# A change to a kernel

A Trainium2 kernel in raw Bass. Each change is traced through the code before it is run; then its result is given, and at the end why.

## The inputs

The reference program's inputs, by name, type and shape:

~~~text
L0_attn_x: float32 [2, 1024, 256]
L0_attn_Wq: float32 [256, 256]
L0_attn_Wk: float32 [256, 256]
L0_attn_Wv: float32 [256, 256]
L0_attn_Wo: float32 [256, 256]
L0_ffn_router_w: float32 [256, 16]
L0_ffn_W1: float32 [16, 256, 512]
L0_ffn_W2: float32 [16, 512, 256]
L1_attn_Wq_down: float32 [256, 48]
L1_attn_q_norm_w: float32 [48]
L1_attn_Wq_up: float32 [48, 2048]
L1_attn_Wq_rope: float32 [256, 1024]
L1_attn_Wkv_down: float32 [256, 64]
L1_attn_kv_norm_w: float32 [64]
L1_attn_Wk_up: float32 [64, 2048]
L1_attn_Wv_up: float32 [64, 2048]
L1_attn_Wk_rope: float32 [256, 1024]
L1_attn_Wout: float32 [2048, 256]
L1_ffn_base_w: float32 [256, 256]
L1_ffn_base_b: float32 [256]
L1_ffn_router_w: float32 [8, 256]
L1_ffn_router_b: float32 [8]
L1_ffn_lora_A: float32 [8, 256, 16]
L1_ffn_lora_B: float32 [8, 16, 256]
~~~

## The kernel

This version passes the check below. Parts that the changes do not touch are left out, as marked.

~~~python
from contextlib import ExitStack
import numpy as np
import concourse.bass as bass
from concourse import mybir
F32 = mybir.dt.float32
F32R = mybir.dt.float32r
I32 = mybir.dt.int32
U32 = mybir.dt.uint32
ALU = mybir.AluOpType
ACT = mybir.ActivationFunctionType
AX_X = mybir.AxisListType.X
AX_XY = mybir.AxisListType.XY
P = 128
BATCH, SEQ, D = 2, 1024, 256
NT = BATCH * SEQ // P
TB = SEQ // P
KD = D // P
LN_EPS = 1e-5
NE, FF, TOP = 16, 512, 2
# ... lines 20 to 27 stand in the diff
NG0 = H0 // HG
VW = 32
H1, RD, HD1, DQL, DKVL = 16, 64, 128, 48, 64
NP1 = H1 // 2
NLAT = DQL + DKVL
LEAST = -3.0e38
MLA_SCALE = float(HD1 + RD) ** -0.5
# ... lines 35 to 41 stand in the diff
C_FLOOR = C_EPS + 2
C_CNT = C_FLOOR + 1
C_END = C_CNT + TB
class Sem:
    def __init__(self, handle, each, rep, pool_dma):
        self.handle, self.base = handle, each * rep + (0 if pool_dma else 1)
    def at(self, n):
        return self.base + n
def bcast(ap, axis, n):
    ap = ap.unsqueeze(axis)
    shape = list(ap.shape)
    shape[axis] = n
    return ap.to_broadcast(shape)
class Core:
# ... lines 56 to 59 left out
    def sb(self, ctx, name, shape, dt=F32):
        return ctx.enter_context(self.nc.sbuf_tensor(name, shape, dt))
    def sem(self, name, each=0, rep=0, pool_dma=False):
        if name not in self.handles:
            self.handles[name] = self.ctx.enter_context(self.nc.semaphore(name))
            if not pool_dma:
                self.fresh.append(self.handles[name])
        return Sem(self.handles[name], each, rep, pool_dma)
    def credit(self, sp):
        for handle in self.fresh:
# ... lines 70 to 73 left out
def norm_stats_dve(dve, g, s_mv):
    for t in range(NT):
        dve.bn_aggr(g.MV[:, t, :], g.ST[:, t, :]).then_inc(s_mv.handle, 1)
def norm_sd_act(act, g, s_mv, s_sd):
    act.wait_ge(s_mv.handle, s_mv.at(NT))
    act.activation(g.SD[:, :], g.MV[:, :, 1], ACT.Sqrt, bias=g.C[:, C_EPS:C_EPS + 1]).then_inc(s_sd.handle, NB4)
def norm_rs_dve(dve, g, s_sd, s_rs):
    dve.wait_ge(s_sd.handle, s_sd.at(NB4))
    dve.reciprocal(g.RS[:, :], g.SD[:, :]).then_inc(s_rs.handle, NB4)
    dve.wait_ge(s_rs.handle, s_rs.at(NB4))
def part_sd_act(act, g, s_mv, s_sd, n):
    tiles = slice(n * NT // NB4, (n + 1) * NT // NB4)
    act.wait_ge(s_mv.handle, s_mv.at((n + 1) * NT // NB4))
    act.activation(g.SD[:, tiles], g.MV[:, tiles, 1], ACT.Sqrt, bias=g.C[:, C_EPS:C_EPS + 1]).then_inc(s_sd.handle, 1)
def part_rs_dve(dve, g, s_sd, s_rs, n):
    tiles = slice(n * NT // NB4, (n + 1) * NT // NB4)
    dve.wait_ge(s_sd.handle, s_sd.at(n + 1))
    dve.reciprocal(g.RS[:, tiles], g.SD[:, tiles]).then_inc(s_rs.handle, 1)
# ... lines 92 to 113 stand in the diff
    def __init__(self, g, rep):
        S = lambda name, each, **kind: g.sem("moe_" + name, each, rep, **kind)
        self.g = g
        self.s_yd = S("expert_out_stored", 16 * NTILE, pool_dma=True)
        self.s_in = [S(f"sums_loaded{n}", 32) for n in range(self.NG)]
        self.s_first, self.s_second, self.s_stats = S("first_added", NT), S("second_added", NT), S("row_stats", NT)
        self.rep = rep
# ... lines 121 to 123 left out
    def load(self, sp, groups):
        rows = lambda k: self.g.YG[k * NT * P:(k + 1) * NT * P, :].rearrange("(p t) d -> p t d", t=NT)
        sp.wait_ge(self.s_yd.handle, self.s_yd.at(16 * NTILE))
        for n in groups:
            tiles = slice(n * self.PER, (n + 1) * self.PER)
            ring = slice(n % 2 * self.PER, (n % 2 + 1) * self.PER)
            if n >= 2:
                sp.wait_ge(self.s_second.handle, self.s_second.at((n - 1) * self.PER))
            sp.dma_start(self.Y1[:, tiles, :], rows(0)[:, tiles, :]).then_inc(self.s_in[n].handle, 16)
            sp.dma_start(self.Y2[:, ring, :], rows(1)[:, tiles, :]).then_inc(self.s_in[n].handle, 16)
    def add(self, dve, q, s_mv):
        g = self.g
        tiles = range(2 * q, 2 * q + 2)
        dve.wait_ge(self.s_in[q // 2].handle, self.s_in[q // 2].at(32))
        for t in tiles:
            dve.scalar_tensor_tensor(g.X[:, t, :], self.Y1[:, t, :], g.GH[:, 0, t:t + 1], g.X[:, t, :], ALU.mult, ALU.add).then_inc(self.s_first.handle, 1)
        for t in tiles:
            dve.wait_ge(self.s_first.handle, self.s_first.at(t + 1))
            dve.scalar_tensor_tensor(g.X[:, t, :], self.Y2[:, t % (NT // 2), :], g.GH[:, 1, t:t + 1], g.X[:, t, :], ALU.mult, ALU.add).then_inc(self.s_second.handle, 1)
        for t in tiles:
            dve.wait_ge(self.s_second.handle, self.s_second.at(t + 1))
            dve.bn_stats(g.ST[:, t, :], g.X[:, t, :]).then_inc(self.s_stats.handle, 1)
# ... lines 146 to 155 stand in the diff
    s_max, s_idx = S("top_values", NT), S("top_experts", NT)
# ... lines 157 to 180 stand in the diff
        I8 = sb("I8", [P, NT, 8], U32)
        IF = sb("IF", [P, NT, 8])
        OH = sb("OH", [P, 2, NT, NE])
# ... lines 184 to 244 stand in the diff
                def then_wait(ins):
# ... lines 246 to 258 stand in the diff
                        dve.max(M8[:, t, :], LG[:, t, :]).then_inc(s_max.handle, 1)
                    for t in range(BT * b, BT * (b + 1)):
                        dve.wait_ge(s_max.handle, s_max.at(t + 1))
# ... lines 262 to 270 stand in the diff
                    if b == 0:
                        dve.tensor_reduce(MS[:, 1, :], by_expert, AX_X, ALU.add).then_inc(s_sum.handle, 1)
                    else:
# ... lines 274 to 303 stand in the diff
                pad = NE // 2
                then_wait(dve.tensor_copy(TP[:, 0, pad:], TE[:, :]))
                src, dist = 0, 1
# ... lines 307 to 326 stand in the diff
                then_wait(dve.tensor_scalar(GA[:, :], GR[:, :], 0.5, None, ALU.mult))
                then_wait(dve.tensor_tensor(GB[:, :], GA[:, :], GE[:, :], ALU.mult))
                then_wait(dve.tensor_tensor(LO[:, :], IF[:, :, 0], IF[:, :, 1], ALU.is_lt))
                then_wait(dve.tensor_scalar(HI[:, :], LO[:, :], -1.0, 1.0, ALU.mult, ALU.add))
                then_wait(dve.tensor_tensor(PT[:, 0, :, 0], GA[:, :], LO[:, :], ALU.mult))
                then_wait(dve.tensor_tensor(PT[:, 0, :, 1], GB[:, :], HI[:, :], ALU.mult))
                then_wait(dve.tensor_tensor(PT[:, 1, :, 0], GA[:, :], HI[:, :], ALU.mult))
# ... lines 334 to 349 stand in the diff
                        dve.wait_ge(s_y.handle, s_y.at(2 * i))
                        dve.tensor_copy(HT[:, u], bank(4 + u)[:, :].rearrange("p (k s) -> p k s", s=P)).then_inc(s_thc.handle, 1)
                    for u in range(2):
# ... lines 353 to 360 stand in the diff
                for t in range(NT):
                    act.wait_ge(s_xtp.handle, s_xtp.at(t + 1))
                    if t >= BT:
                        act.wait_ge(s_lgp.handle, s_lgp.at(t - BT + 1))
                    act.copy(XT[:, t % BT], bank(t % 2)[:, 0:KD * P].rearrange("p (k s) -> p k s", s=P)).then_inc(s_xtc.handle, 1)
                    if t % BT == BT - 1:
# ... lines 367 to 374 stand in the diff
                with act.Fori(0, NTILE // 2) as i:
                    for u in range(2):
                        act.wait_ge(s_h.handle, s_h.at(2 * i + u + 1))
                        act.wait_ge(s_thp.handle, s_thp.at(2 * i))
                        act.activation(HS[:, u, :], bank(2 + u)[:, :], ACT.Silu).then_inc(s_hs.handle, 1)
                    for u in range(2):
                        act.wait_ge(s_y.handle, s_y.at(2 * i + u + 1))
                        act.wait_ge(s_yf.handle, s_yf.at(i))
                        act.copy(YS[:, u, :], bank(6 + u)[:, 0:D]).then_inc(s_yc.handle, 1)
            @block.tensor
# ... lines 385 to 391 stand in the diff
                    if t % BT == 0 and b >= 2:
                        pe.wait_ge(s_lgc.handle, s_lgc.at(b - 1))
                    for k in range(KD):
                        ins = pe.matmul(bank(2 + b % 2)[:, t % BT * NE:(t % BT + 1) * NE], XT[:, t % BT, k, :], RW[:, k, :], start=(k == 0), stop=(k == KD - 1))
                    ins.then_inc(s_lgp.handle, 1)
                def batch(b):
                    for t in range(BT * b, BT * (b + 1)):
                        pe.wait_ge(s_xn.handle, s_xn.at(t + 1))
# ... lines 400 to 407 left out
                def ranks(b):
                    pe.wait_ge(s_msk.handle, s_msk.at(b + 1))
                    if b:
                        pe.wait_ge(s_sum.handle, s_sum.at(b))
                    if b >= 2:
                        pe.wait_ge(s_pos.handle, s_pos.at(b - 1))
                    out = bank(4 + b % 2)[:, 0:BT * NE].rearrange("p (t e) -> p t e", e=NE)
                    pe.matmul(out, tri, MK[:, BT * b:BT * (b + 1), :], start=True, stop=False)
                    if b:
                        pe.matmul(out, one, bcast(MS[:, b, :], 1, BT), start=False, stop=False)
                    for a in range(BT - 1):
                        ins = pe.matmul(out[:, a + 1:BT, :], one, bcast(MK[:, BT * b + a, :], 1, BT - 1 - a), start=False, stop=(a == BT - 2))
                    ins.then_inc(s_cnt.handle, 1)
# ... lines 421 to 431 stand in the diff
                def slots_t(u, j, loads):
                    pe.wait_ge(s_xs[u].handle, s_xs[u].at(16 * loads))
                    for k in range(KD):
                        ins = pe.transpose(bank(u)[:, k * P:(k + 1) * P], XS[:, u, k * P:(k + 1) * P], ident)
                    ins.then_inc(s_tap.handle, 1)
                slots_t(0, 0, 1)
                slots_t(1, 1, 1)
                with pe.Fori(0, NTILE // 2) as i:
# ... lines 440 to 454 left out
                    for u in range(2):
                        pe.wait_ge(s_thc.handle, s_thc.at(2 * i + u + 1))
                        pe.wait_ge(s_yc.handle, s_yc.at(2 * i))
                        for k in range(KF):
                            ins = pe.matmul(bank(6 + u)[:, 0:D], HT[:, u, k, :], W2[:, experts[u], k, :], start=(k == 0), stop=(k == KF - 1))
# ... lines 460 to 483 stand in the diff
    s_mv, s_sd, s_rs = norm_sems(g, 1)
    s_xn, s_xtp, s_xtc, s_vp, s_vc = S("xn_tile"), S("xnT_in_psum"), S("xnT_copied"), S("values_in_psum"), S("values_copied")
    s_suf, s_lp, s_lc = S("later_tiles"), S("later_in_psum"), S("later_copied")
# ... lines 487 to 492 left out
    HB = SEQ // 2
# ... lines 494 to 538 left out
    with ExitStack() as ctx:
        sb = lambda name, shape, dt=F32: g.sb(ctx, "att_" + name, shape, dt)
        WQK, WV, WO = sb("Wqk", [P, KD, NG0, P]), sb("Wv", [P, KD, D]), sb("Wo", [P, KD, D])
        XNS, XT = sb("XNS", [P, 2, D]), sb("XT", [P, KD, BATCH * SEQ])
        VV, VS, LV = sb("VV", [P, NT, H0 * VW]), sb("VS", [P, TB - 2, D]), sb("LV", [P, TB, D])
        QT, KT = sb("QT", [P, 2, HG, SEQ], F32R), sb("KT", [P, 2, 2, SEQ], F32R)
        SH, SL = sb("SH", [P, SEQ]), sb("SL", [P, SEQ])
        PT, OT = sb("PT", [P, 2, HG, HB]), sb("OT", [P, HB])
# ... lines 547 to 553 left out
        bank, banks = g.bank, g.banks
        ident = g.C[:, C_ID:C_ID + P]
        one = g.C[:, C_ONE:C_ONE + P]
# ... lines 557 to 570 left out
        with nc.Block() as block:
# ... lines 572 to 592 left out
            def _(pool):
# ... lines 594 to 626 left out
                def out_rows(G, q):
# ... lines 628 to 828 left out
            def _(act):
# ... lines 830 to 884 left out
                ones = lambda n: bcast(one, 1, n)
# ... lines 886 to 926 left out
            def _(dve):
# ... lines 928 to 941 left out
                def low(G, half, src):
# ... lines 943 to 1033 left out
def lora_stage(nc, g, dram, rep, ahead=None):
    S = lambda name, each: g.sem("lora_" + name, each, rep)
    s_w = S("weights", 64)
    s_mv, s_sd, s_rs = norm_sems(g, 3 + 2 * rep)
    s_xn, s_xtp, s_xtc = S("xn_tile", NT), S("xnT_in_psum", NT), S("xnT_copied", NT)
# ... lines 1039 to 1042 left out
    NR = 4
    HT = NT // 2
    with ExitStack() as ctx:
        sb = lambda name, shape, dt=F32: g.sb(ctx, f"lora{rep}_{name}", shape, dt)
        WB, WL, BL, BI = sb("Wbase", [P, KD, D]), sb("Wlora", [P, KD, NL]), sb("B", [P, D]), sb("biases", [P, D + LE])
        XN, XT, HB = sb("XN", [P, NR, D]), sb("XT", [P, NT, KD, P]), sb("HB", [P, D])
        ML, LG = sb("ML", [P, NT, NL]), sb("LG", [P, NT, LE])
        MX, SH, EX, SM, RC, PB = sb("MX", [P, NT]), sb("SH", [P, NT, LE]), sb("EX", [P, NT, LE]), sb("SM", [P, NT]), sb("RC", [P, NT]), sb("PB", [P, NT, LE])
        M8, I8, IF = sb("M8", [P, NT, 8]), sb("I8", [P, NT, 8], U32), sb("IF", [P, NT, 8])
        OH, G1, G2, TS, TR, GT = sb("OH", [P, 2, NT, LE]), sb("G1", [P, NT, LE]), sb("G2", [P, NT, LE]), sb("TS", [P, NT]), sb("TR", [P, NT]), sb("GT", [P, NT, LE])
        GM, MT = sb("GM", [P, NR, LE * LR]), sb("MT", [P, NR, P])
        sums = g.sums.buffers(ctx) if ahead else None
        bank = g.bank
        ident = g.C[:, C_ID:C_ID + P]
        with nc.Block() as block:
# ... lines 1058 to 1196 left out
            def _(dve):
# ... lines 1198 to 1217 left out
                def then_wait(ins):
                    n[0] += 1
                    ins.then_inc(s_step.handle, 1)
                    dve.wait_ge(s_step.handle, s_step.at(n[0]))
                def routed(h):
                    ts = slice(h * HT, (h + 1) * HT)
                    dve.wait_ge(s_mid.handle, s_mid.at((h + 1) * HT))
                    then_wait(dve.tensor_tensor(LG[:, ts, :], ML[:, ts, LE * LR:NL], bcast(BI[:, D:D + LE], 1, HT), ALU.add))
                    then_wait(dve.tensor_reduce(MX[:, ts], LG[:, ts, :], AX_X, ALU.max))
                    then_wait(dve.tensor_tensor(SH[:, ts, :], LG[:, ts, :], bcast(MX[:, ts], 2, LE), ALU.subtract))
                    dve.wait_ge(s_e.handle, s_e.at(h + 1))
                    then_wait(dve.tensor_reduce(SM[:, ts], EX[:, ts, :], AX_X, ALU.add))
                    then_wait(dve.reciprocal(RC[:, ts], SM[:, ts]))
                    then_wait(dve.tensor_tensor(PB[:, ts, :], EX[:, ts, :], bcast(RC[:, ts], 2, LE), ALU.mult))
                    for t in range(h * HT, (h + 1) * HT):
                        dve.max(M8[:, t, :], PB[:, t, :]).then_inc(s_max.handle, 1)
                    for t in range(h * HT, (h + 1) * HT):
                        dve.wait_ge(s_max.handle, s_max.at(t + 1))
                        dve.max_index(I8[:, t, :], M8[:, t, :], PB[:, t, :]).then_inc(s_idx.handle, 1)
                    dve.wait_ge(s_idx.handle, s_idx.at((h + 1) * HT))
                    then_wait(dve.tensor_copy(IF[:, ts, :], I8[:, ts, :]))
                    iota = bcast(g.C[:, C_IOTA:C_IOTA + LE], 1, HT)
                    for k in range(2):
                        then_wait(dve.tensor_tensor(OH[:, k, ts], iota, bcast(IF[:, ts, k], 2, LE), ALU.is_equal))
                    then_wait(dve.tensor_tensor(G1[:, ts, :], OH[:, 0, ts], bcast(M8[:, ts, 0], 2, LE), ALU.mult))
                    then_wait(dve.tensor_tensor(G2[:, ts, :], OH[:, 1, ts], bcast(M8[:, ts, 1], 2, LE), ALU.mult))
                    then_wait(dve.tensor_tensor(SH[:, ts, :], G1[:, ts, :], G2[:, ts, :], ALU.add))
                    then_wait(dve.tensor_tensor(TS[:, ts], M8[:, ts, 0], M8[:, ts, 1], ALU.add))
                    then_wait(dve.reciprocal(TR[:, ts], TS[:, ts]))
                    then_wait(dve.tensor_scalar(TS[:, ts], TR[:, ts], LORA_SCALE, None, ALU.mult))
                    then_wait(dve.tensor_tensor(GT[:, ts, :], SH[:, ts, :], bcast(TS[:, ts], 2, LE), ALU.mult))
# ... lines 1249 to 1275 left out
class LatentWeights:
    def __init__(self, nc, g, ctx, up):
        S = lambda name: g.sem("mla_" + name)
        self.s_w, self.s_w2, self.s_gk = S("weights"), S("up_weights"), S("key_map_zeroed")
        self.s_abp, self.s_abc, self.s_wdl = S("absorbed_in_psum"), S("absorbed_copied"), S("down_low")
        self.s_wp, self.s_wh, self.s_wl = S("pair_weights"), S("pair_weights_high"), S("pair_weights_low")
        sb = lambda name, shape, dt=F32: g.sb(ctx, "mla_" + name, shape, dt)
# ... lines 1283 to 1288 left out
        self.GH, self.GL = sb("GH", [DKVL, P], F32R), sb("GL", [DKVL, P], F32R)
        self.WQT, self.WKT, self.WVT = (g.sb(up, "mla_" + n, [P, H1, m]) for n, m in (("WqT", DQL), ("WkT", DKVL), ("WvT", DKVL)))
        self.WOU, self.WD = g.sb(up, "mla_Wout", [P, H1, D]), g.sb(up, "mla_Wdown", [P, KD, NLAT])
def mla_stage(nc, g, dram, up):
    S = lambda name: g.sem("mla_" + name)
    s_fill, s_made = S("rows_filled"), S("filled")
    s_mv, s_sd, s_rs = norm_sems(g, 4)
    s_xn, s_xtp, s_xth, s_xtl = S("xn_tile"), S("xnT_in_psum"), S("xnT_high"), S("xnT_low")
# ... lines 1297 to 1308 left out
    HB = SEQ // 2
# ... lines 1310 to 1312 left out
    A, B, C = 0, 1, 7
# ... lines 1314 to 1330 left out
    with ExitStack() as ctx:
        sb = lambda name, shape, dt=F32: g.sb(ctx, "mla_" + name, shape, dt)
        WN, WDH, WDL, RO = up.WN, up.WDH, up.WDL, up.RO
        GK, UV, WP, WH, WL, GH, GL = up.GK, up.UV, up.WP, up.WH, up.WL, up.GH, up.GL
        bank, banks = g.bank, g.banks
        ident = g.C[:, C_ID:C_ID + P]
        one = g.C[:, C_ONE:C_ONE + DKVL]
# ... lines 1338 to 1343 left out
        SH, SL = sb("SH", [P, 3, HB]), sb("SL", [P, 3, HB])
        PT, PS = sb("PT", [P, 3, 2 * HB]), sb("PS", [P, 2 * HB])
        OT = sb("OT", [P, HB])
# ... lines 1347 to 1366 left out
        with nc.Block() as block:
# ... lines 1368 to 1763 left out
            def _(dve):
# ... lines 1765 to 1767 left out
                for b in range(BATCH):
# ... lines 1769 to 1941 left out
                    for i in range(TB):
                        if b + 1 < BATCH:
                            if i == TB - 3:
                                block_max(after, 0)
# ... lines 1946 to 1952 stand in the diff
            g.credit(sp)
            sp.dma_start(out.rearrange("b (t p) d -> p (b t) d", p=P), g.X[:, :, :]).then_inc(s_out.handle, 16)
            sp.wait_ge(s_out.handle, s_out.at(16))
def macaron_program(nc, dram, out, stages="mamlLl"):
    with ExitStack() as ctx:
        g = Core(nc, ctx)
        g.X = g.sb(ctx, "X", [P, NT, D])
        g.C = g.sb(ctx, "C", [P, C_END])
        g.ST = g.sb(ctx, "ST", [P, NT, 6])
        g.MV = g.sb(ctx, "MV", [P, NT, 2])
# ... lines 1963 to 1981 stand in the diff
            attention_stage(nc, g, dram)
        if stages.count("m") > 1:
            experts(1)
        with ExitStack() as held:
            with ExitStack() as up:
# ... lines 1987 to 1992 left out
def shape_constants():
# ... lines 1994 to 2006 left out
    cos, sin = np.cos(ang).astype(np.float32), np.sin(ang).astype(np.float32)
    rope = np.stack([np.tile(cos.T, (4, 1)), np.tile(sin.T, (4, 1))], 1)
    return c, np.ascontiguousarray(rope)
def lay_out(a):
    f = np.ascontiguousarray
# ... lines 2012 to 2017 stand in the diff
    heads = lambda w: w.reshape(D, NG0, HG // 2, 2, DH0).transpose(0, 1, 3, 4, 2).reshape(D, NG0, HG * DH0)
    r["Wqk"] = f(chunks(np.concatenate([heads(a["L0_attn_Wq"]), heads(a["L0_attn_Wk"])], 2).reshape(D, -1)).reshape(P, KD, NG0, P))
# ... lines 2020 to 2036 left out
def kernel(**inputs):
# ... lines 2038 to 2040 left out
    arrays, dram = {}, {}
    for name, a in lay_out({k: np.asarray(v) for k, v in inputs.items()}).items():
        arrays[f"in_{name}_dram"] = a
        dram[name] = nc.dram_tensor(f"in_{name}_dram", a.shape, F32, kind="ExternalInput").ap()
# ... lines 2045 to 2048 left out
~~~

## The check

Each version is built for the chip and then run in the instruction-level simulator with its race detector on. The run must end, and the outputs must be finite and agree with the reference within bounds. A version can fail by a data race, a semaphore race, a deadlock, NaN or inf, wrong values, a read of memory that it has not written, or a refusal by the build. The simulator fills memory that was never written with NaN and refuses most reads of bytes that still belong to an earlier tile. The race detector takes semaphore waits and drains, with what follows from them, as order. Queue order serves between TensorE's matmuls and transposes, except in the row-tile case below; on another engine it does not order a compute instruction's write after an earlier compute instruction's read, whatever the distance. It also counts as data races, when nothing orders them, two engines on one PSUM bank and 32-partition quadrant, reads included; two matmuls from different row tiles of one tiling mode into one bank and quadrant; and two Pool instructions in which different Q7 cores both read or both write the same 16 partitions, the cores being counted from each operand's start partition. A wait on an engine's compute instruction covers its earlier compute instructions. Most reads of SBUF or PSUM bytes last written under another tensor's name are refused, padding included.

## Change 1, to the kernel above

~~~diff
--- before.py
+++ after.py
@@ -20,8 +20,6 @@
 KF = FF // P
 NTILE = 48
 assert NTILE >= NT * TOP + NE - 1 and NTILE % 2 == 0
-ROWS = NT * P + P
-DX = D + 2
 NB4 = 4
 H0, DH0 = 16, 16
 HG = 4
@@ -35,7 +33,7 @@
 RMS_EPS = 1e-6
 LE, LR = 8, 16
 LORA_SCALE = 2.0
-MOE_STEPS = 58
+MOE_STEPS = 84
 LORA_STEPS = 32
 C_ID, C_ONE, C_TRI, C_LOW, C_IOTA, C_TILE = 0, 128, 256, 384, 512, 528
 C_EPS = C_TILE + NTILE + 2
@@ -92,22 +90,26 @@
     dve.wait_ge(s_rs.handle, s_rs.at(n + 1))
 def normalize(dve, g, out, t):
     return dve.tensor_scalar(out, g.X[:, t, :], g.MV[:, t, 0:1], g.RS[:, bass.ds(t, 1)], ALU.subtract, ALU.mult)
-def load_stage(nc, g, dram):
-    s_in = g.sem("x_moved", 16, 0)
+def load_stage(nc, g, dram, expert_loads):
+    s_in = [g.sem(f"x_loaded{n}") for n in range(NB4)]
     s_c = g.sem("loaded_constants")
     with nc.Block() as block:
         @block.sync
         def _(sp):
             g.credit(sp)
-            sp.dma_start(g.X[:, :, :], dram["x"].rearrange("(t p) d -> p t d", p=P)).then_inc(s_in.handle, 16)
+            for n in range(NB4):
+                tiles = slice(n * NT // NB4, (n + 1) * NT // NB4)
+                sp.dma_start(g.X[:, tiles, :], dram["x"].rearrange("(t p) d -> p t d", p=P)[:, tiles, :]).then_inc(s_in[n].handle, 16)
             sp.dma_start(g.C[:, :], dram["const"]).then_inc(s_c.handle, 16)
+            expert_loads(sp)
             sp.wait_ge(s_c.handle, s_c.at(16))
         @block.vector
         def _(dve):
             dve.memset(g.Z[:, :], 0.0)
-            dve.wait_ge(s_in.handle, s_in.at(16))
-            with dve.Fori(0, NT) as t:
-                dve.bn_stats(g.ST[:, t, :], g.X[:, t, :])
+            for n in range(NB4):
+                dve.wait_ge(s_in[n].handle, s_in[n].at(16))
+                for t in range(n * NT // NB4, (n + 1) * NT // NB4):
+                    dve.bn_stats(g.ST[:, t, :], g.X[:, t, :])
 class ExpertSums:
     NG = 4
     PER = NT // NG
@@ -146,10 +148,21 @@
         for t in tiles:
             dve.wait_ge(self.s_stats.handle, self.s_stats.at(t + 1))
             dve.bn_aggr(g.MV[:, t, :], g.ST[:, t, :]).then_inc(s_mv.handle, 1)
+def expert_weights(g, dram, rep):
+    S = lambda name, each: g.sem("moe_" + name, each, rep)
+    s_rw, s_w1, s_w2 = S("loaded_router", 32), S("loaded_W1", 64), S("loaded_W2", 64)
+    def load(sp):
+        sp.dma_start(g.RW[:, :, :], dram["router_w"]).then_inc(s_rw.handle, 16)
+        sp.dma_start(g.LANES[:, :], dram["lanes"]).then_inc(s_rw.handle, 16)
+        for e in range(0, NE, 4):
+            sp.dma_start(g.W1[:, e:e + 4], dram["W1"][:, e:e + 4]).then_inc(s_w1.handle, 16)
+        for e in range(0, NE, 4):
+            sp.dma_start(g.W2[:, e:e + 4], dram["W2"][:, e:e + 4]).then_inc(s_w2.handle, 16)
+    return load
 def moe_stage(nc, g, dram, rep):
     S = lambda name, each, **kind: g.sem("moe_" + name, each, rep, **kind)
     s_w1, s_w2 = S("loaded_W1", 64), S("loaded_W2", 64)
-    s_rw = S("loaded_router", 16)
+    s_rw = S("loaded_router", 32)
     s_mv, s_sd, s_rs = norm_sems(g, 2 * rep)
     s_xn, s_xtp, s_xtc = S("xn_tile", NT), S("xnT_in_psum", NT), S("xnT_copied", NT)
     s_lgp, s_lgc = S("logits_in_psum", NT), S("logits_copied", NB4)
@@ -157,24 +170,23 @@
     s_dve = S("routing_step", MOE_STEPS)
     s_gap, s_exp = S("gap", 1), S("gap_exp", 1)
     s_msk, s_sum, s_cnt, s_tot = S("mask", NB4), S("pairs_so_far", NB4), S("ranks_in_psum", NB4), S("totals_in_psum", 1)
-    s_pos, s_ei, s_ri, s_e2 = S("slots", NB4), S("tile_experts", 1), S("tile_rows", 1), S("tile_experts_doubled", 1)
-    s_tz, s_zt = S("tail_rows", 1), S("tails_zeroed", 16 * NE + 16)
-    s_sc = S("rows_scattered", 32 * NT, pool_dma=True)
-    s_xs = [S(f"slots_loaded{u}", 16 * (NTILE // 2 + 1)) for u in range(2)]
+    s_pos, s_ei = S("ranks_read", NB4), S("tile_experts", 1)
+    s_ln, s_tl, s_map = S("lane_ones", NB4), S("tile_rows", NB4), S("slot_map_in_psum", 1)
+    s_xr, s_gi, s_di = S("rows_stored", 16 * NB4), S("slot_rows", 1), S("out_rows", 1)
+    s_xs = [S(f"slots_loaded{u}", 16 * (NTILE // 2 + 1), pool_dma=True) for u in range(2)]
     s_tap, s_tac = S("slotsT_in_psum", NTILE + 2), S("slotsT_copied", NTILE + 2)
     s_h, s_hs = S("hidden_in_psum", NTILE), S("hidden", NTILE)
     s_thp, s_thc = S("hiddenT_in_psum", NTILE), S("hiddenT_copied", NTILE)
     s_y, s_yc = S("expert_out_in_psum", NTILE), S("expert_out_copied", NTILE)
     s_yd = S("expert_out_stored", 16 * NTILE, pool_dma=True)
-    s_yf, s_df, s_di = S("expert_out_free", NTILE // 2), S("out_row", NTILE + 2), S("out_row_index", NTILE + 2)
-    s_pl, s_zr = S("places", 2), S("empty_rows", 2)
+    s_yf = S("expert_out_free", NTILE // 2)
     g.sums = ExpertSums(g, rep)
+    s_begun = S("begun", 0)
     BT = NT // NB4
     AHEAD = 2
     with ExitStack() as ctx:
         sb = lambda name, shape, dt=F32: g.sb(ctx, f"moe{rep}_{name}", shape, dt)
-        W2 = sb("W2", [P, NE, KF, D])
-        RW = sb("RW", [P, KD, NE])
+        RW, W2 = g.RW, g.W2
         XT = sb("XT", [P, BT, KD, P])
         LG = sb("LG", [P, NT, NE])
         M8 = sb("M8", [P, NT, 8])
@@ -184,61 +196,43 @@
         MK = sb("MK", [P, NT, NE])
         MB = sb("MB", [P, NE])
         MS = sb("MS", [P, NB4 + 1, NE])
-        BASE = sb("BASE", [P, NE])
-        SL = sb("SL", [P, NT, NE])
+        KI = sb("KI", [P, 2, NT])
         PT = sb("PT", [P, 2, NT, NE])
         PF = sb("PF", [P, 2, NT])
-        PI, GH = sb("PI", [P, 2, NT], I32), g.GH
-        PC, E2, DF, DI = sb("PC", [P, 1]), sb("E2", [P, NTILE + 2]), sb("DF", [P, NTILE + 2]), sb("DI", [P, NTILE + 2], I32)
+        RI, QI = (sb(n, [P, 2, NT], I32) for n in ("RI", "QI"))
+        QF, LF, JB, JF, R = (sb(n, [P, 2, NT]) for n in ("QF", "LF", "JB", "JF", "R"))
+        TH = sb("TH", [P, 2, NT, NTILE + 2], F32R)
+        MN, MA, HB, ZR, ZD, S1, S2, DUM = (sb(n, [P, NTILE + 2]) for n in ("MN", "MA", "HB", "ZR", "ZD", "S1", "S2", "DUM"))
+        GI, DI = (sb(n, [P, NTILE + 2], I32) for n in ("GI", "DI"))
+        PC, DC = sb("PC", [P, 1]), sb("DC", [P, 2])
         LO, HI, GA, GB = (sb(n, [P, NT]) for n in ("LO", "HI", "GA", "GB"))
+        GH = g.GH
         NI = sb("NI", [P, NE], I32)
         NI2 = sb("NI2", [P, NE], I32)
-        TE = sb("TE", [P, NE])
+        TE, TX = sb("TE", [P, NE]), sb("TX", [P, NE])
         TP = sb("TP", [P, 2, NE // 2 + NE])
-        TZF, TZ = sb("TZF", [1, NE]), sb("TZ", [1, NE], I32)
         CM, EF = sb("CM", [P, NTILE + 2, NE]), sb("EF", [P, NTILE + 2])
-        EC, ES, R1, R2, R3 = (sb(n, [1, NTILE + 2]) for n in ("EC", "ES", "R1", "R2", "R3"))
-        EI, RI = (sb(n, [1, NTILE + 2], I32) for n in ("EI", "RI"))
+        EC, EI = sb("EC", [1, NTILE + 2]), sb("EI", [1, NTILE + 2], I32)
         GP = sb("GP", [P, NT])
         GE = sb("GE", [P, NT])
         GS = sb("GS", [P, NT])
         GR = sb("GR", [P, NT])
-        XS = sb("XS", [P, 2, DX])
+        with ExitStack() as early:
+            LH = g.sb(early, f"moe{rep}_LH", [P, 2, NT, P], F32R)
+        XS = sb("XS", [P, 2, D])
         ST = sb("ST", [P, 2, KD, P])
         HS = sb("HS", [P, 2, FF])
         HT = sb("HT", [P, 2, KF, P])
         YS = sb("YS", [P, 2, D])
         bank = g.bank
-        def zero_tails(engine, first, end):
-            engine.wait_ge(s_tz.handle, s_tz.at(1))
-            with engine.Fori(first, end) as e:
-                row = engine.value_load(TZ[0:1, bass.ds(e, 1)], min_val=0, max_val=NE * ROWS - P)
-                engine.dma_start(g.XG[bass.ds(row, P), :], g.ZX[:, :]).then_inc(s_zt.handle, 16)
+        rank_view = lambda b: bank(4 + b % 2)[:, 0:BT * NE].rearrange("p (t e) -> p t e", e=NE)
+        slot_map = bank(7)[:, 0:NTILE + 2]
         with nc.Block(no_gpsimd_drain=True) as block:
             @block.sync
             def _(sp):
                 g.credit(sp)
-                sp.dma_start(RW[:, :, :], dram["router_w"]).then_inc(s_rw.handle, 16)
-                for e in range(0, NE, 4):
-                    sp.dma_start(g.W1[:, e:e + 4], dram["W1"][:, e:e + 4]).then_inc(s_w1.handle, 16)
-                for e in range(0, NE, 4):
-                    sp.dma_start(W2[:, e:e + 4], dram["W2"][:, e:e + 4]).then_inc(s_w2.handle, 16)
-                sp.wait_ge(s_zr.handle, s_zr.at(2))
-                sp.dma_start(g.XG[NE * ROWS:NE * ROWS + P, :], g.ZX[:, :]).then_inc(s_zt.handle, 16)
-                zero_tails(sp, 0, NE // 2)
-                sp.wait_ge(s_ri.handle, s_ri.at(1))
-                sp.wait_ge(s_zt.handle, s_zt.at(16 * NE + 16))
-                sp.wait_ge(s_sc.handle, s_sc.at(32 * NT))
-                def load_slots(u, j):
-                    row = sp.value_load(RI[0:1, bass.ds(j, 1)], min_val=0, max_val=NE * ROWS)
-                    sp.dma_start(XS[:, u, :], g.XG[bass.ds(row, P), :]).then_inc(s_xs[u].handle, 16)
-                for u in range(2):
-                    load_slots(u, u)
-                with sp.Fori(0, NTILE // 2) as i:
-                    for u in range(2):
-                        sp.wait_ge(s_tap.handle, s_tap.at(2 * i + u + 1))
-                        sp.wait_ge(s_di.handle, s_di.at(2 * i + u + 1))
-                        load_slots(u, 2 * i + u + 2)
+                if rep:
+                    expert_weights(g, dram, rep)(sp)
             @block.vector
             def _(dve):
                 n = [0]
@@ -246,13 +240,14 @@
                     n[0] += 1
                     ins.then_inc(s_dve.handle, 1)
                     dve.wait_ge(s_dve.handle, s_dve.at(n[0]))
+                dve.wait_ge(s_begun.handle, s_begun.at(0))
                 norm_stats_dve(dve, g, s_mv)
                 norm_rs_dve(dve, g, s_sd, s_rs)
                 iota = g.C[:, C_IOTA:C_IOTA + NE]
                 def normalized(b):
                     for t in range(BT * b, BT * (b + 1)):
-                        normalize(dve, g, g.XN[:, t, 0:D], t).then_inc(s_xn.handle, 1)
-                def routed(b):
+                        normalize(dve, g, g.XN[:, t, :], t).then_inc(s_xn.handle, 1)
+                def chosen(b):
                     ts = slice(BT * b, BT * (b + 1))
                     dve.wait_ge(s_lgc.handle, s_lgc.at(b + 1))
                     for t in range(BT * b, BT * (b + 1)):
@@ -262,9 +257,10 @@
                         dve.max_index(I8[:, t, :], M8[:, t, :], LG[:, t, :]).then_inc(s_idx.handle, 1)
                     dve.wait_ge(s_idx.handle, s_idx.at(BT * (b + 1)))
                     then_wait(dve.tensor_copy(IF[:, ts, :], I8[:, ts, :]))
-                    dve.tensor_tensor(g.XN[:, ts, D + 1], IF[:, ts, 0], IF[:, ts, 1], ALU.add)
+                    dve.tensor_tensor(KI[:, 0, ts], IF[:, ts, 0], IF[:, ts, 1], ALU.min)
+                    then_wait(dve.tensor_tensor(KI[:, 1, ts], IF[:, ts, 0], IF[:, ts, 1], ALU.max))
                     for k in range(2):
-                        then_wait(dve.tensor_tensor(OH[:, k, ts], bcast(iota, 1, BT), bcast(IF[:, ts, k], 2, NE), ALU.is_equal))
+                        then_wait(dve.tensor_tensor(OH[:, k, ts], bcast(iota, 1, BT), bcast(KI[:, k, ts], 2, NE), ALU.is_equal))
                     dve.tensor_tensor(MK[:, ts, :], OH[:, 0, ts], OH[:, 1, ts], ALU.add).then_inc(s_msk.handle, 1)
                     dve.wait_ge(s_msk.handle, s_msk.at(b + 1))
                     by_expert = MK[:, ts, :].rearrange("p t e -> p e t")
@@ -274,30 +270,40 @@
                         then_wait(dve.tensor_reduce(MB[:, :], by_expert, AX_X, ALU.add))
                         dve.wait_ge(s_sum.handle, s_sum.at(b))
                         dve.tensor_tensor(MS[:, b + 1, :], MS[:, b, :], MB[:, :], ALU.add).then_inc(s_sum.handle, 1)
+                def lanes_of(b):
+                    ts = slice(BT * b, BT * (b + 1))
                     dve.wait_ge(s_cnt.handle, s_cnt.at(b + 1))
-                    then_wait(dve.tensor_tensor(SL[:, ts, :], bank(4 + b % 2)[:, 0:BT * NE].rearrange("p (t e) -> p t e", e=NE),
-                                                bcast(BASE[:, :], 1, BT), ALU.add))
-                    then_wait(dve.tensor_tensor(PT[:, :, ts], OH[:, :, ts], bcast(SL[:, ts, :], 1, 2), ALU.mult))
+                    dve.tensor_tensor(PT[:, :, ts], OH[:, :, ts], bcast(rank_view(b), 1, 2), ALU.mult).then_inc(s_pos.handle, 1)
+                    dve.wait_ge(s_pos.handle, s_pos.at(b + 1))
                     then_wait(dve.tensor_reduce(PF[:, :, ts], PT[:, :, ts], AX_X, ALU.add))
-                    dve.tensor_copy(PI[:, :, ts], PF[:, :, ts]).then_inc(s_pos.handle, 1)
-                then_wait(dve.tensor_scalar(BASE[:, :], iota, float(ROWS), None, ALU.mult))
-                then_wait(dve.memset(TP[:, :, :], 0.0))
-                dve.memset(g.ZX[:, 0:D], 0.0).then_inc(s_zr.handle, 1)
-                dve.memset(g.ZX[:, D + 1:DX], 1000.0)
-                dve.tensor_scalar(PC[:, :], g.C[:, C_CNT:C_CNT + 1], -1.0 / P, (SEQ - 1.0) / P, ALU.mult, ALU.add).then_inc(s_pl.handle, 1)
-                dve.wait_ge(s_pl.handle, s_pl.at(1))
-                dve.tensor_scalar(g.XN[:, :, D], g.C[:, C_TILE:C_TILE + NT], 1.0 / (NT * P), PC[:, 0:1], ALU.mult, ALU.add).then_inc(s_pl.handle, 1)
-                dve.tensor_scalar(g.ZX[:, D:D + 1], PC[:, :], 1.0 / NT, float(TOP), ALU.mult, ALU.add).then_inc(s_zr.handle, 1)
+                    then_wait(dve.tensor_copy(RI[:, :, ts], PF[:, :, ts]))
+                    then_wait(dve.tensor_scalar(QI[:, :, ts], RI[:, :, ts], 7, None, ALU.arith_shift_right))
+                    then_wait(dve.tensor_copy(QF[:, :, ts], QI[:, :, ts]))
+                    then_wait(dve.scalar_tensor_tensor(LF[:, :, ts], QF[:, :, ts], -float(P), PF[:, :, ts], ALU.mult, ALU.add))
+                    for k in range(2):
+                        ins = dve.tensor_tensor(LH[:, k, ts, :], bcast(g.LANES[:, :], 1, BT), bcast(LF[:, k, ts], 2, P), ALU.is_equal)
+                    ins.then_inc(s_ln.handle, 1)
+                def slot_constants():
+                    low, tile = g.C[:, C_CNT:C_CNT + 1], g.C[:, C_TILE:C_TILE + NTILE // 2 + 1]
+                    then_wait(dve.memset(TP[:, :, :], 0.0))
+                    then_wait(dve.tensor_scalar(PC[:, :], low, -float(NT), NT * (SEQ - 1.0) + 1.0, ALU.mult, ALU.add))
+                    then_wait(dve.tensor_scalar(R[:, 0, :], g.C[:, C_TILE:C_TILE + NT], 1.0, PC[:, 0:1], ALU.mult, ALU.add))
+                    then_wait(dve.tensor_scalar(R[:, 1, :], R[:, 0, :], -1.0, None, ALU.mult))
+                    for u in range(2):
+                        then_wait(dve.tensor_scalar(DC[:, u:u + 1], low, -1.0, SEQ + TOP * NT * P + u * P, ALU.mult, ALU.add))
+                        then_wait(dve.tensor_scalar(DUM.rearrange("p (a u) -> p u a", u=2)[:, u, :], tile, 0.0, DC[:, u:u + 1], ALU.mult, ALU.add))
                 for b in range(AHEAD):
                     normalized(b)
+                slot_constants()
                 for b in range(NB4):
-                    routed(b)
+                    chosen(b)
+                    if b:
+                        lanes_of(b - 1)
                     if b + AHEAD < NB4:
                         normalized(b + AHEAD)
+                dve.tensor_tensor(GP[:, :], M8[:, :, 1], M8[:, :, 0], ALU.subtract).then_inc(s_gap.handle, 1)
                 dve.wait_ge(s_tot.handle, s_tot.at(1))
                 totals = bank(6)[:, 0:NE]
-                then_wait(dve.tensor_tensor(TZF[:, :], totals[0:1, :], BASE[0:1, :], ALU.add))
-                dve.tensor_copy(TZ[:, :], TZF[:, :]).then_inc(s_tz.handle, 1)
                 then_wait(dve.tensor_scalar(NI[:, :], totals, float(P - 1), None, ALU.add))
                 then_wait(dve.tensor_scalar(NI2[:, :], NI[:, :], 7, None, ALU.arith_shift_right))
                 then_wait(dve.tensor_copy(TE[:, :], NI2[:, :]))
@@ -307,20 +313,36 @@
                 while dist < NE:
                     then_wait(dve.tensor_tensor(TP[:, 1 - src, pad:], TP[:, src, pad:], TP[:, src, pad - dist:pad - dist + NE], ALU.add))
                     src, dist = 1 - src, 2 * dist
-                then_wait(dve.tensor_tensor(CM[:, :, :], bcast(TP[:, src, pad:], 1, NTILE + 2),
-                                            bcast(g.C[:, C_TILE:C_TILE + NTILE + 2], 2, NE), ALU.is_le))
+                then_wait(dve.tensor_tensor(TX[:, :], TP[:, src, pad:], TE[:, :], ALU.subtract))
+                then_wait(dve.tensor_tensor(PT[:, :, :], OH[:, :, :], bcast(bcast(TX[:, :], 1, NT), 1, 2), ALU.mult))
+                then_wait(dve.tensor_reduce(JB[:, :, :], PT[:, :, :], AX_X, ALU.add))
+                lanes_of(NB4 - 1)
+                then_wait(dve.tensor_tensor(JF[:, :, :], JB[:, :, :], QF[:, :, :], ALU.add))
+                tiles = g.C[:, C_TILE:C_TILE + NTILE + 2]
+                for b in range(NB4):
+                    ts = slice(BT * b, BT * (b + 1))
+                    ones = CM.rearrange("p j e -> p (j e)").rearrange("p (u k t j) -> p u k t j", u=2, k=2, t=BT)[:, b % 2]
+                    for k in range(2):
+                        ins = dve.tensor_tensor(ones[:, k], bcast(tiles, 1, BT), bcast(JF[:, k, ts], 2, NTILE + 2), ALU.is_equal)
+                    then_wait(ins)
+                    for k in range(2):
+                        ins = dve.tensor_tensor(TH[:, k, ts, :], ones[:, k], bcast(R[:, k, ts], 2, NTILE + 2), ALU.mult)
+                    ins.then_inc(s_tl.handle, 1)
+                dve.wait_ge(s_tl.handle, s_tl.at(NB4))
+                then_wait(dve.tensor_tensor(CM[:, :, :], bcast(TP[:, src, pad:], 1, NTILE + 2), bcast(tiles, 2, NE), ALU.is_le))
                 then_wait(dve.tensor_reduce(EF[:, :], CM[:, :, :], AX_X, ALU.add))
                 then_wait(dve.tensor_scalar(EC[:, :], EF[0:1, :], float(NE - 1), None, ALU.min))
                 dve.tensor_copy(EI[:, :], EC[:, :]).then_inc(s_ei.handle, 1)
-                then_wait(dve.tensor_tensor(CM[0:1, :, :], CM[0:1, :, :], bcast(TE[0:1, :], 1, NTILE + 2), ALU.mult))
-                then_wait(dve.tensor_reduce(ES[:, :], CM[0:1, :, :], AX_X, ALU.add))
-                then_wait(dve.tensor_tensor(R1[:, :], g.C[0:1, C_TILE:C_TILE + NTILE + 2], ES[:, :], ALU.subtract))
-                then_wait(dve.tensor_scalar(R2[:, :], R1[:, :], float(P), None, ALU.mult))
-                then_wait(dve.scalar_tensor_tensor(R3[:, :], EF[0:1, :], float(ROWS), R2[:, :], ALU.mult, ALU.add))
-                then_wait(dve.tensor_scalar(R1[:, :], R3[:, :], float(NE * ROWS), None, ALU.min))
-                dve.tensor_copy(RI[:, :], R1[:, :]).then_inc(s_ri.handle, 1)
-                dve.tensor_scalar(E2[:, :], EF[:, :], float(NE - 1), 2.0, ALU.min, ALU.mult).then_inc(s_e2.handle, 1)
-                dve.tensor_tensor(GP[:, :], M8[:, :, 1], M8[:, :, 0], ALU.subtract).then_inc(s_gap.handle, 1)
+                dve.wait_ge(s_map.handle, s_map.at(1))
+                then_wait(dve.tensor_scalar(MN[:, :], slot_map, -1.0, None, ALU.mult))
+                then_wait(dve.tensor_tensor(MA[:, :], slot_map, MN[:, :], ALU.max))
+                dve.tensor_scalar(GI[:, :], MA[:, :], 1.0, -1.0, ALU.max, ALU.add).then_inc(s_gi.handle, 1)
+                then_wait(dve.tensor_scalar(HB[:, :], MN[:, :], 0.5, float(NT * P), ALU.is_gt, ALU.mult))
+                then_wait(dve.tensor_scalar(ZR[:, :], MA[:, :], 0.5, None, ALU.is_lt))
+                then_wait(dve.tensor_tensor(ZD[:, :], ZR[:, :], DUM[:, :], ALU.mult))
+                then_wait(dve.tensor_tensor(S1[:, :], MA[:, :], HB[:, :], ALU.add))
+                then_wait(dve.tensor_tensor(S2[:, :], S1[:, :], ZD[:, :], ALU.add))
+                dve.tensor_scalar(DI[:, :], S2[:, :], -1.0, None, ALU.add).then_inc(s_di.handle, 1)
                 dve.wait_ge(s_exp.handle, s_exp.at(1))
                 then_wait(dve.tensor_scalar(GS[:, :], GE[:, :], 1.0, None, ALU.add))
                 then_wait(dve.reciprocal(GR[:, :], GS[:, :]))
@@ -334,16 +356,9 @@
                 then_wait(dve.tensor_tensor(PT[:, 1, :, 1], GB[:, :], LO[:, :], ALU.mult))
                 then_wait(dve.tensor_tensor(GH[:, :, :], PT[:, :, :, 0], PT[:, :, :, 1], ALU.add))
                 assert n[0] == MOE_STEPS, n[0]
-                def out_row(u, j):
-                    dve.scalar_tensor_tensor(DF[:, bass.ds(j, 1)], XS[:, u, D + 1:DX], E2[:, bass.ds(j, 1)], XS[:, u, D:D + 1], ALU.is_lt, ALU.add).then_inc(s_df.handle, 1)
-                    dve.wait_ge(s_df.handle, s_df.at(j + 1))
-                    dve.tensor_scalar(DI[:, bass.ds(j, 1)], DF[:, bass.ds(j, 1)], float(NT * P), None, ALU.mult).then_inc(s_di.handle, 1)
-                dve.wait_ge(s_e2.handle, s_e2.at(1))
                 for u in range(2):
                     dve.wait_ge(s_tap.handle, s_tap.at(u + 1))
                     dve.tensor_copy(ST[:, u], bank(u)[:, 0:KD * P].rearrange("p (k s) -> p k s", s=P)).then_inc(s_tac.handle, 1)
-                    dve.wait_ge(s_xs[u].handle, s_xs[u].at(16))
-                    out_row(u, u)
                 with dve.Fori(0, NTILE // 2) as i:
                     for u in range(2):
                         dve.wait_ge(s_thp.handle, s_thp.at(2 * i + u + 1))
@@ -353,8 +368,6 @@
                         dve.wait_ge(s_tap.handle, s_tap.at(2 * i + u + 3))
                         dve.wait_ge(s_h.handle, s_h.at(2 * i + u + 1))
                         dve.tensor_copy(ST[:, u], bank(u)[:, 0:KD * P].rearrange("p (k s) -> p k s", s=P)).then_inc(s_tac.handle, 1)
-                        dve.wait_ge(s_xs[u].handle, s_xs[u].at(16 * (i + 2)))
-                        out_row(u, 2 * i + u + 2)
             @block.scalar
             def _(act):
                 norm_sd_act(act, g, s_mv, s_sd)
@@ -367,8 +380,9 @@
                         b = t // BT
                         act.wait_ge(s_lgp.handle, s_lgp.at(t + 1))
                         act.copy(LG[:, t - BT + 1:t + 1, :].rearrange("p t e -> p (t e)"), bank(2 + b % 2)[:, 0:BT * NE]).then_inc(s_lgc.handle, 1)
+                        act.wait_ge(s_xn.handle, s_xn.at(t + 1))
+                        act.dma_start(g.XR.rearrange("(p t) d -> p t d", t=NT)[:, t - BT + 1:t + 1, :], g.XN[:, t - BT + 1:t + 1, :]).then_inc(s_xr.handle, 16)
                 nc.scalar.preload_act_table(ACT.Exp)
-                zero_tails(act, NE // 2, NE)
                 act.wait_ge(s_gap.handle, s_gap.at(1))
                 act.activation(GE[:, :], GP[:, :], ACT.Exp).then_inc(s_exp.handle, 1)
                 nc.scalar.preload_act_table(ACT.Silu)
@@ -385,7 +399,7 @@
             def _(pe):
                 ident = g.C[:, C_ID:C_ID + P]
                 tri, one = g.C[:, C_TRI:C_TRI + P], g.C[:, C_ONE:C_ONE + P]
-                pe.wait_ge(s_rw.handle, s_rw.at(16))
+                pe.wait_ge(s_rw.handle, s_rw.at(32))
                 def logits_of(t):
                     b = t // BT
                     pe.wait_ge(s_xtc.handle, s_xtc.at(t + 1))
@@ -421,11 +435,19 @@
                 for b in range(AHEAD):
                     batch(b)
                 for b in range(NB4):
+                    if b == NB4 - 1:
+                        pe.wait_ge(s_sum.handle, s_sum.at(NB4))
+                        pe.matmul(bank(6)[:, 0:NE], one, MS[:, NB4, :], start=True, stop=True).then_inc(s_tot.handle, 1)
                     ranks(b)
                     if b + AHEAD < NB4:
                         batch(b + AHEAD)
-                pe.wait_ge(s_sum.handle, s_sum.at(NB4))
-                pe.matmul(bank(6)[:, 0:NE], one, MS[:, NB4, :], start=True, stop=True).then_inc(s_tot.handle, 1)
+                for b in range(NB4):
+                    pe.wait_ge(s_ln.handle, s_ln.at(b + 1))
+                    pe.wait_ge(s_tl.handle, s_tl.at(b + 1))
+                    for k in range(2):
+                        for t in range(BT * b, BT * (b + 1)):
+                            ins = pe.matmul(slot_map, LH[:, k, t, :], TH[:, k, t, :], start=(b == 0 and k == 0 and t == 0), stop=(b == NB4 - 1 and k == 1 and t == NT - 1))
+                ins.then_inc(s_map.handle, 1)
                 pe.wait_ge(s_w1.handle, s_w1.at(64))
                 pe.wait_ge(s_w2.handle, s_w2.at(64))
                 pe.wait_ge(s_ei.handle, s_ei.at(1))
@@ -460,24 +482,25 @@
                         ins.then_inc(s_y.handle, 1)
             @block.gpsimd
             def _(pool):
-                for t in range(NT):
-                    if t % BT == 0:
-                        pool.wait_ge(s_pos.handle, s_pos.at(t // BT + 1))
-                        pool.wait_ge(s_xn.handle, s_xn.at(t + BT))
-                        pool.wait_ge(s_pl.handle, s_pl.at(2))
-                    for k in range(2):
-                        pool.indirect_dma_start(g.XG, bass.IndirectOffsetOnAxis(PI[:, k, t:t + 1], 0),
-                                                g.XN[:, t, :], None).then_inc(s_sc.handle, 16)
-                for j in range(NTILE):
-                    if j:
-                        pool.wait_ge(s_yd.handle, s_yd.at(16 * j))
-                        if j % 2 == 0:
-                            pool.sem_inc(s_yf.handle, 1)
-                    pool.wait_ge(s_di.handle, s_di.at(j + 1))
-                    pool.wait_ge(s_yc.handle, s_yc.at(j + 1))
-                    pool.indirect_dma_start(g.YG, bass.IndirectOffsetOnAxis(DI[:, j:j + 1], 0), YS[:, j % 2, :], None).then_inc(s_yd.handle, 16)
-                pool.wait_ge(s_yd.handle, s_yd.at(16 * NTILE))
-                pool.sem_inc(s_yf.handle, 1)
+                def gather(j):
+                    pool.indirect_dma_start(XS[:, j % 2, :], None, g.XR, bass.IndirectOffsetOnAxis(GI[:, j:j + 1], 0)).then_inc(s_xs[j % 2].handle, 16)
+                pool.wait_ge(s_xr.handle, s_xr.at(16 * NB4))
+                pool.wait_ge(s_gi.handle, s_gi.at(1))
+                for j in range(2):
+                    gather(j)
+                for j in range(2, 4):
+                    pool.wait_ge(s_tap.handle, s_tap.at(j - 1))
+                    gather(j)
+                pool.wait_ge(s_di.handle, s_di.at(1))
+                for i in range(NTILE // 2):
+                    for j in range(2 * i + 4, min(2 * i + 6, NTILE + 2)):
+                        pool.wait_ge(s_tap.handle, s_tap.at(j - 1))
+                        gather(j)
+                    for j in range(2 * i, 2 * i + 2):
+                        pool.wait_ge(s_yc.handle, s_yc.at(j + 1))
+                        pool.indirect_dma_start(g.YG, bass.IndirectOffsetOnAxis(DI[:, j:j + 1], 0), YS[:, j % 2, :], None).then_inc(s_yd.handle, 16)
+                    pool.wait_ge(s_yd.handle, s_yd.at(32 * (i + 1)))
+                    pool.sem_inc(s_yf.handle, 1)
 def attention_stage(nc, g, dram):
     S = lambda name, **kind: g.sem("att_" + name, **kind)
     s_w, s_fill, s_afill, s_c, s_zero = S("weights"), S("filled"), S("filled_by_act"), S("masks"), S("max_rows_cleared")
@@ -1946,7 +1969,7 @@
                             maxima(after, beside(i))
                         updated(b, i)
 def store_stage(nc, g, out):
-    s_out = g.sem("x_moved", 16, 1)
+    s_out = g.sem("x_moved")
     with nc.Block() as block:
         @block.sync
         def _(sp):
@@ -1963,19 +1986,21 @@
         g.SD = g.sb(ctx, "SD", [P, NT])
         g.Z = g.sb(ctx, "Z", [P, D])
         g.RS = g.sb(ctx, "RS", [P, NT])
-        g.XG = nc.dram_tensor("slots_in", [NE * ROWS + P, DX], F32, kind="Internal").ap()
-        g.YG = nc.dram_tensor("slots_out", [TOP * NT * P + P, D], F32, kind="Internal").ap()
+        g.XR = nc.dram_tensor("rows_in", [NT * P, D], F32, kind="Internal").ap()
+        g.YG = nc.dram_tensor("rows_out", [TOP * NT * P + 2 * P, D], F32, kind="Internal").ap()
         PS = ctx.enter_context(nc.psum_tensor("PS", [P, 8, 512], F32))
         g.bank = lambda n: PS[:, n, :]
         g.banks = lambda n, m: PS[:, n:n + m, :].rearrange("p b c -> p (b c)")
         g.GH = g.sb(ctx, "GH", [P, 2, NT])
         def experts(rep):
             with ExitStack() as moe:
-                g.XN = g.sb(moe, f"XN{rep}", [P, NT, DX])
-                g.ZX = g.sb(moe, f"ZX{rep}", [P, DX])
+                g.XN = g.sb(moe, f"XN{rep}", [P, NT, D])
                 g.W1 = g.sb(moe, f"W1_{rep}", [P, NE, KD, FF])
+                g.W2 = g.sb(moe, f"W2_{rep}", [P, NE, KF, D])
+                g.RW = g.sb(moe, f"RW{rep}", [P, KD, NE])
+                g.LANES = g.sb(moe, f"lanes{rep}", [P, P])
                 if rep == 0:
-                    load_stage(nc, g, dram)
+                    load_stage(nc, g, dram, expert_weights(g, dram, rep))
                 moe_stage(nc, g, dram, rep)
         experts(0)
         if "a" in stages:
@@ -2012,6 +2037,7 @@
     chunks = lambda w: w.reshape(w.shape[0] // P, P, -1).transpose(1, 0, 2)
     const, rope = shape_constants()
     r = {"const": const, "rope": rope, "x": f(a["L0_attn_x"].reshape(BATCH * SEQ, D))}
+    r["lanes"] = f(np.tile(np.arange(P, dtype=np.float32), (P, 1)))
     r["router_w"] = f(chunks(a["L0_ffn_router_w"]))
     r["W1"] = f(a["L0_ffn_W1"].reshape(NE, KD, P, FF).transpose(2, 0, 1, 3))
     r["W2"] = f(a["L0_ffn_W2"].reshape(NE, KF, P, D).transpose(2, 0, 1, 3))
~~~

### Trace

1. Hunks in order.
 - ROWS and DX go; MOE_STEPS becomes 84.
 - load_stage loads X in four pieces (x_loaded0..3) and issues the expert loads.
 - expert_weights is new: RW, LANES, W1, W2.
 - moe_stage drops the XG scatter. New are the buffers KI, RI, QI, QF, LF, JB, JF, R, TH, LH (freed before XS), MN..DUM, GI, DI, DC, TX, and the semaphores s_begun, s_ln, s_tl, s_map, s_xr, s_gi, s_di. s_xs becomes pool_dma.
 - SP loses the slot loads. DVE builds a slot map. ACT stores XN to XR. PE forms the map in bank 7 and moves the totals before ranks(3). Pool gathers and stores.
 - store_stage, the DRAM sizes and "lanes" follow.

2. Step count. slot_constants: memset, PC, two R, two each of DC and DUM = 8. chosen: 4 per batch plus MB three times = 19, total 27. lanes_of: 5 x 4 = 20, total 47. NI, NI2, TE, the TP copy and four scan steps: 55. TX, PT, JB, JF: 59. Four `then_wait(ins)`: 63. CM, EF, EC: 66. MN, MA: 68. HB to S2: 73. GS, GR: 75. GA to GH: 9, giving 84. The assert holds.

3. Space, in bytes per partition rounded up to 32. X, C (589 words), ST, MV, SD, Z, RS, GH: 20,544. XN 16,384, W1 and W2 131,072, RW 128, LANES 512: 168,640. XT 4,096, LG 1,024, M8/I8/IF 1,536, OH 2,048, MK 1,024, MB 64, MS 320: 178,752. KI 128, PT 2,048, PF 128, RI/QI 256, five [P,2,NT] 640, TH 6,400: 188,352. MN..DUM 1,792, GI/DI 448, PC/DC 64, LO..GB 256, NI/NI2 128, TE/TX 128, TP 192, CM 3,200, EF 224, EC/EI 448, GP..GR 256: 195,488. LH 16,384 makes 211,872. The Trainium skill's SBUF page gives about 208 KiB usable, 212,992. It fits by about 1 KiB. XS, ST, HS, HT, YS take 2+2+4+4+2 = 14 KiB, less than LH's 16.

4. Loads. expert_weights runs as an argument before load_stage, so its semaphores are fresh at that credit. `s_rw.at(32)` is 33: the credit plus two DMAs. W1 reaches 65. In rep 1 the base is 33 for s_rw and the target 65, again met. X pieces have one semaphore each. s_begun.at(0) is 1, given by the credit and still held in rep 1. Does DVE read LANES before it lands? PE waits for s_rw before any logits, and DVE's chosen waits for s_lgc behind that; closed.

5. Slot values. The removed PC formula implies C_CNT = SEQ-1-p. PC becomes 16p+1; R[:, 0, t] = 16p+t+1, from 1 to 2048, and R[:, 1] is its negative. XR is viewed "(p t) d", so row 16p+t is right. Lane is rank minus 128 x (rank >> 7); tile is TX (exclusive prefix) plus the quotient. F32R has reduced precision, as the high/low halves elsewhere suggest; would 2047 survive? It needs 11 significant bits and 2048 is a power of two; the Trainium skill does not give the width. R is bounded so that an 11-bit significand is enough. A small risk stays.

6. Empty slots. The map holds 0, GI = max(0,1)-1 = 0, a written row. DC_u = 1024+4096+128u-(1023-p) = 4097+128u+p, so DI = 4096+128u+p, at most 4351 in YG's 4352 rows. For k = 1, MN > 0.5 adds 2048, so DI = 2048+row. ExpertSums reads rows(1) there. KI orders the experts by index and GH uses LO and HI the same way.

7. CM reuse: 50 x 16 = 800 = 2 x 2 x 4 x 50. At b = 0 half 0 is written, waited on and read by TH. At b = 2 half 0 is written again. Is TH of b = 0 finished? The wait on b = 1's ones covers earlier DVE instructions, TH of b = 0 among them. At b = 3 the wait of b = 2 covers b = 1. Before `CM[:, :, :]` is written stands `dve.wait_ge(s_tl.handle, s_tl.at(NB4))`. Ordered.

8. PE and DVE around ranks. ranks(2) waits for s_pos 1, from lanes_of(0), which DVE runs after chosen(1). ranks(3) waits for s_pos 2, from lanes_of(1) after chosen(2). PE waits for s_sum 4 before the totals; chosen(3) supplies it and needs only batch 3, done at PE's b = 1. DVE then takes totals before lanes_of(3), and PE issues totals before ranks(3). No cycle. EI comes before the wait on s_map; s_map needs only s_ln and s_tl 4, both earlier on DVE.

9. Bank 7. Only the first matmul starts and the last stops, which fits the Trainium skill's PSUM rule that the first of a group clears the bits. DVE reads after s_map with MN and MA. Can PE's output matmul into bank 7 meet those reads? PE first needs s_xs, which needs a gather after s_gi, and GI follows MA's wait. Ordered. Bank 6's totals read is earlier still.

10. LH overlaid. XS is written by a gather after s_gi, so after s_map and every matmul on LH. ST, HS, HT and YS are written after slots_t, further down the chain. Each is filled under its own name before its read.

11. Pool. Gathers 0 and 1 start after s_xr 64, the sum of all four stores. Gather 2 waits for s_tap 1 (slot 0 transposed), gather 3 for 2. At i = 0: gathers 4, 5 wait for taps 3, 4. At i = 12: 28, 29 wait for 27, 28. At i = 23 the range is empty. Each parity gets 25 gathers, 400, matching `16 * (NTILE // 2 + 1)`; only one per semaphore is in flight, since its predecessor was waited for by PE.
 Lines 440 to 454 are left out; taps 2i+3 and 2i+4 must come there before the y matmuls, and DVE's ST copy agrees. Pool then has no wait on its own later work.

12. Stores 2i and 2i+1 fly together on s_yd. Real rows are unique and dummy rows differ by parity, so destinations are disjoint; the wait for 32(i+1) needs both in full. s_yf then rises to i+1, and ACT's `s_yf.at(i)` lets YS be rewritten only after the previous pair landed. The old scatters into XG also overlapped.

13. Removed waits. DVE no longer reads XS, so its s_xs waits have no reader left; XS reuse depends on PE alone, through s_tap. ACT's XR store waits for s_xn(t+1), and no write to the stored tiles of XN follows.

14. Forecast. No fault is met. The riskiest access is the gather into XS over LH, closed by `pool.wait_ge(s_gi.handle, s_gi.at(1))` behind s_map. Remaining doubt is F32R precision, the tight space and the hidden PE lines. A pass is expected.

Verdict before the run: it passes the check (chance of passing: 83 in 100).

### Result

The version passed the check. It also gave the right result on a Trainium2 chip.

## Why change 1 passed

A near version failed with a semaphore race:

~~~text
SemaphoreRace: PE (I-612) waits for semaphore $111 moe_xn_tile >= 2, which can be met by SP (I-118) (incremented it to 1), DVE (I-177) (incremented it to 2) and also by DVE (I-177) (incremented it to 2), DVE (I-178) (incremented it to 3), DVE (I-179) (incremented it to 4), DVE (I-180) (incremented it to 5), DVE (I-181) (incremented it to 6), DVE (I-182) (incremented it to 7), DVE (I-183) (incremented it to 8), DVE (I-184) (incremented it to 9): on hardware the wait may pass after either.
~~~

From that version to this one:

~~~diff
--- before.py
+++ after.py
@@ -182,4 +182,5 @@
     s_yf = S("expert_out_free", NTILE // 2)
     g.sums = ExpertSums(g, rep)
+    s_begun = S("begun", 0)
     BT = NT // NB4
     AHEAD = 2
@@ -240,4 +241,5 @@
                     ins.then_inc(s_dve.handle, 1)
                     dve.wait_ge(s_dve.handle, s_dve.at(n[0]))
+                dve.wait_ge(s_begun.handle, s_begun.at(0))
                 norm_stats_dve(dve, g, s_mv)
                 norm_rs_dve(dve, g, s_sd, s_rs)
~~~

The place that could break is the start of moe_stage's routing in the first pass. SP gives every fresh semaphore one credit, and `Sem.at` counts it, so PE's first wait on moe_xn_tile is for 2. Without the credit, two DVE increments also reach 2.

The near version's message says this: SP (I-118) plus DVE (I-177) meet the wait, and so do the DVE increments I-177 to I-184 alone, the eight of `normalized` for two batches.

The kernel before the change was protected without an explicit line. Its `then_wait` on BASE and TP and its wait `s_pl.at(1)` came before `normalized`. Those semaphores are created after s_xn, so their credits likely follow its credit. The change puts `normalized` ahead of `slot_constants`. The waits still left before it, in norm_rs_dve, are on semaphores created before s_xn.

The two added lines close this. s_begun is created after moe_stage's other semaphores, and `dve.wait_ge(s_begun.handle, s_begun.at(0))` holds DVE until that credit. That rests on `credit` walking `self.fresh` in order; its body is partly left out. The rule is that an increment which the wait did not count, and which can help to meet it in place of one that it counted, must be ordered after the wait or after the increments that it counted; the message reports a case that breaks it.

The trace in hindsight. The forecast was right, but the trace missed the deciding risk. Step 4 finds that s_begun.at(0) is 1, "given by the credit", without asking what the wait orders. Step 13 lists removed waits without the `then_wait` and s_pl waits that used to precede `normalized`. Step 14 names the gather over LH as the riskiest access instead.

One detail is false: step 1 lists RI, DI and s_di as new, but all three names stand in the lines the change removes, DI with the same shape; nothing later rests on it. The recount agrees: 84 steps, 211,872 bytes, 25 gathers per parity.

Step 5 rested on an F32R width, and step 11 on left-out PE lines. The simulator pass settles both for that run, along with the fit in SBUF; the correct chip result agrees.

To carry over. Where each semaphore's starting credit comes from another engine, check when work moves to the start of a stage that a wait on a later-given credit still precedes its first increment.
